# A change to a kernel

A Trainium2 kernel in raw Bass. Each change is traced through the code before it is run; then its result is given, and at the end why.

## The inputs

The reference program's inputs, by name, type and shape:

~~~text
x: float32 [3125, 256]
src: int32 [100000]
dst: int32 [100000]
edge_weight: float32 [100000]
L0_gnn_W: float32 [2, 256, 256]
L0_gnn_attn_l: float32 [2, 256]
L0_gnn_attn_r: float32 [2, 256]
L0_gnn_bias: float32 [2, 256]
L0_ffn_Wg: float32 [256, 8]
L0_ffn_bg: float32 [8]
L0_ffn_W1: float32 [8, 256, 512]
L0_ffn_b1: float32 [8, 512]
L0_ffn_W2: float32 [8, 512, 256]
L0_ffn_b2: float32 [8, 256]
L1_ffn_W_gat: float32 [256, 16]
L1_ffn_att_src: float32 [4, 4]
L1_ffn_att_dst: float32 [4, 4]
L1_ffn_b_gat: float32 [16]
L1_ffn_ln_gamma: float32 [16]
L1_ffn_ln_beta: float32 [16]
L1_ffn_W1: float32 [4, 256, 512]
L1_ffn_b1: float32 [4, 512]
L1_ffn_W2: float32 [4, 512, 256]
L1_ffn_b2: float32 [4, 256]
L1_ffn_edge_index: int32 [2, 65536]
L2_gnn_W_nb: float32 [256, 256]
L2_gnn_b_nb: float32 [256]
L2_gnn_W_self: float32 [256, 256]
L2_gnn_b_self: float32 [256]
L2_ffn_router_w1: float32 [256, 128]
L2_ffn_router_b1: float32 [128]
L2_ffn_router_w2: float32 [128, 6]
L2_ffn_router_b2: float32 [6]
L2_ffn_expert_w1: float32 [6, 256, 256]
L2_ffn_expert_b1: float32 [6, 256]
L2_ffn_expert_w2: float32 [6, 256, 256]
L2_ffn_expert_b2: float32 [6, 256]
L2_ffn_expert_w3: float32 [6, 256, 256]
L2_ffn_expert_b3: float32 [6, 256]
L3_gnn_W: float32 [256, 8, 32]
L3_gnn_att_src: float32 [8, 32]
L3_gnn_att_dst: float32 [8, 32]
L3_gnn_bias: float32 [256]
L3_ffn_router_w: float32 [8, 256]
L3_ffn_w1: float32 [8, 256, 256]
L3_ffn_b1: float32 [8, 256]
L3_ffn_w2: float32 [8, 256, 256]
L3_ffn_b2: float32 [8, 256]
~~~

## The kernel

This version passes the check below. Parts that the changes do not touch are left out, as marked.

~~~python
from contextlib import ExitStack, contextmanager
import concourse.bass as bass
from concourse import mybir
ALU = mybir.AluOpType
ACT = mybir.ActivationFunctionType
F32 = mybir.dt.float32
I32 = mybir.dt.int32
BF16 = mybir.dt.bfloat16
U32 = mybir.dt.uint32
AX = mybir.AxisListType.X
P = 128
D = 256
KT = D // P
LN_EPS = 1e-5
SLOPE = 0.2
U = 5
# ... lines 17 to 21 left out
HALO = 64
# ... lines 23 to 37 left out
    def sb(self, name, shape, dt=F32):
        return self.stack.enter_context(self.nc.sbuf_tensor(f"{self.name}_{name}", shape, dt))
    def sem(self, name):
        s = self.nc.alloc_semaphore(f"{self.name}_{name}")
        self.sems.append(s)
        return s
# ... lines 44 to 54 left out
        sb = lambda n, shape: stack.enter_context(nc.sbuf_tensor(f"{name}_{n}", shape, F32))
# ... lines 56 to 68 left out
        self.eng, self.sem, self.n = eng, sem, 0
# ... lines 70 to 73 left out
    def add(self, ins):
        self.n += 1
        ins.then_inc(self.sem, 1)
    def join(self):
        self.eng.wait_ge(self.sem, self.n)
# ... lines 79 to 81 left out
def when(eng, c, sem, value):
    eng.wait_ge(sem, value)
    eng.sem_inc(c.passed, 1)
# ... lines 85 to 102 left out
        self.keys = nc.dram_tensor(f"{tag}_keys", (1, P * c.NT), F32, kind="Internal").ap()
        self.ranked = nc.dram_tensor(f"{tag}_ranked", (P * c.NT, 4), I32, kind="Internal").ap()
    def allot(self, st, NT):
        sb = lambda n, shape, dt=F32: st.sb(f"{self.tag}_{n}", shape, dt)
        sem = lambda n: st.sem(f"{self.tag}_{n}")
# ... lines 108 to 111 left out
        self.info, self.mine = sb("info", [P, NT, 4], I32), sb("mine", [P, NT, 4], I32)
# ... lines 113 to 120 left out
        self.at, self.at_i = sb("at", [P, NT]), sb("at_i", [P, NT], I32)
# ... lines 122 to 131 left out
        self.asked, self.filled, self.emptied = (sem(n) for n in ("asked", "filled", "emptied"))
# ... lines 133 to 135 left out
def build_graphs(nc, c, m, g, weight, weights_main, wide_row, setting, x):
    NT = c.NT
    HALF = 7
    FLIP = (2, 7)
    F, FG = m.F, g.F
# ... lines 141 to 143 left out
    first, second = (nc.dram_tensor(f"main_{n}", (P * F + HALO, 2), I32, kind="Internal").ap() for n in ("first", "second"))
    ranks = nc.dram_tensor("gate_ranks", (P * NT, 1), I32, kind="Internal").ap()
    with stage(nc, "graphs") as st:
        sb, sem = st.sb, st.sem
# ... lines 148 to 162 left out
        ordered, apart, descents = (sb(n, [P, 1]) for n in ("ordered", "apart", "descents"))
# ... lines 164 to 191 left out
        ps = c.psum
# ... lines 193 to 765 left out
def prepare(nc, c, name, src, weights, width, norm=True, bias=None, attend=None, transposed=False,
            hidden=None, rows=None, own=None, xn_rows=False, scores=None, neighbours=None, keep_xt=False, add=False, ready=None, lead=False, place=None, kept_rows=None, keep_xn=False, row_bias=None, rectify=False, plus=None, xn_to=None, ahead=None, extremes=None):
    NB = c.NT // U
    H = attend[0] if attend else 0
# ... lines 770 to 776 left out
    with stage(nc, name) as st:
        sb, sem = st.sb, st.sem
# ... lines 779 to 781 left out
        xt = sb("xt", [P, 2, U, D]) if not keep_xt else None
        out_rows = sb("rows", [P, c.NT, row_width]) if rows is not None and kept_rows is None else None
# ... lines 784 to 794 left out
        chain_sem, loaded, weighed, flipped_w = (sem(n) for n in ("chain", "loaded", "weighed", "flipped_w"))
        varied, rooted, normed, flipped, turned = (sem(n) for n in ("varied", "rooted", "normed", "flipped", "turned"))
        multiplied, taken, evacuated = (sem(n) for n in ("multiplied", "taken", "evacuated"))
        stored, spread, hidden_in, hidden_out = (sem(n) for n in ("stored", "spread", "hidden_in", "hidden_out"))
        warmed, warm = sb("warmed", [P, 1]), sem("warm")
        ps = c.psum
# ... lines 801 to 1044 left out
def count_neighbours(nc, c, name, table, base_row, counts):
    PAIRS, HI, SUBS = (c.NT + 1) // 2, c.NT, 8
# ... lines 1047 to 1053 left out
    with stage(nc, name) as st:
        sb, sem = st.sb, st.sem
# ... lines 1056 to 1063 left out
        base_f, size = sb("base_f", [1, c.NT + 1]), sb("size", [1, 2 * (PAIRS + 1)])
# ... lines 1065 to 1067 left out
        chain_sem, sized, spread, known = (sem(n) for n in ("chain", "sized", "spread", "known"))
        idx_in, taken, listed, flipped, copied = (sem(n) for n in ("idx_in", "taken", "listed", "flipped", "copied"))
        marked, used, emptied = ([sem(f"{n}_{a}") for a in "ab"] for n in ("marked", "used", "emptied"))
# ... lines 1071 to 1073 left out
        ps = c.psum
# ... lines 1075 to 1095 left out
        with nc.Block() as block:
# ... lines 1097 to 1138 left out
            def _(act):
                def copy(q):
                    when(act, c, flipped, q + 1)
                    act.activation(turned[:, bass.ds((q % 2) * (2 * P), 2 * P)], ps[:, 4, 0:2 * P], ACT.Copy).then_inc(copied, 1)
                def evict(i, s):
# ... lines 1144 to 1146 left out
                    act.activation(out, ps[:, 2 * a:2 * a + 2, 0:J * HI].rearrange("p t (d h) -> p t h d", h=HI), ACT.Copy).then_inc(emptied[a], 1)
# ... lines 1148 to 1158 left out
                with act.Fori(0, trips_n) as e:
                    when(act, c, flipped_x, e + 1)
                    act.activation(turned[:, 0:2 * P], ps[:, 4, 0:2 * P], ACT.Copy).then_inc(copied_x, 1)
            @block.tensor
            def _(pe):
# ... lines 1164 to 1166 left out
                pe.matmul(ps[:, 6, 0:(PAIRS + 1) * 3], c.ones[0:1, :], wide[:, :, :].rearrange("o i k -> o (i k)"), start=True, stop=True).then_inc(spread, 1)
# ... lines 1168 to 1193 left out
                for a in range(2):
                    pe.wait_ge(emptied[a], PAIRS * HALF + 1)
# ... lines 1196 to 1203 left out
            def _(dve):
                ch = Chain(dve, chain_sem)
                for a in range(2):
                    dve.sem_inc(emptied[a], 1)
# ... lines 1208 to 1220 left out
                dve.wait_ge(spread, 1)
# ... lines 1222 to 1275 left out
                with dve.Fori(0, trips_n) as e:
# ... lines 1277 to 1298 left out
                        ch.restart()
                    dve.sem_inc(added_x, 1)
# ... lines 1301 to 1307 stand in the diff
    NG = (c.NT + G - 1) // G
    LAST, COLS = c.NT - (NG - 1) * G, NG * G
# ... lines 1310 to 1312 left out
    assert HI == Q * QH and COLS == c.NT + 1
    with stage(nc, name) as st:
        sb, sem = st.sb, st.sem
# ... lines 1316 to 1322 stand in the diff
        upper, lower, top = (sb(n, [P, 1]) for n in ("upper", "lower", "top"))
        er, z, m, self_w, self_low = (sb(n, [P, COLS]) for n in ("er", "z", "m", "self_w", "self_low"))
        factors = sb("factors", [P, 6, COLS])
        den, ref = sb("den", [P, COLS]), sb("ref", [P, COLS])
        has, now, rden = (sb(n, [P, G]) for n in ("has", "now", "rden"))
        fade, mix = sb("fade", [P, 2, G]), sb("mix", [P, 2, G])
        warmed, warm = sb("warmed", [P, 1]), sem("warm")
# ... lines 1330 to 1338 stand in the diff
        own = own_rows[:, :].rearrange("p (t w) -> p t w", w=RW)
        half = lambda n: bass.ds(n % 2, 1)
        chunk = lambda q: w[:, q * QH:(q + 1) * QH, :].rearrange("p h d -> p (h d)")
# ... lines 1342 to 1349 stand in the diff
        def bands_of(eng):
            eng.wait_ge(known, 1)
            return eng.value_load(bands_i[0:1, 0:1], min_val=1, max_val=1 << 16)
        with nc.Block() as block:
            @block.sync
            def _(sp):
# ... lines 1356 to 1359 left out
                sp.dma_start(all_rows[:, 0:whole, :], rows[0:whole * P, :].rearrange("(t p) w -> p t w", p=P)).then_inc(loaded, 16)
                sp.dma_start(all_rows[0:c.N - whole * P, whole, :], rows[whole * P:c.N, :]).then_inc(loaded, 16)
                for q in range(Q):
                    sp.sem_inc(counts_in[q], 16)
                bands = bands_of(sp)
                with sp.Fori(0, bands) as b:
                    with sp.Fori(0, NG) as g:
                        for q in range(Q):
                            when(sp, c, weighed, (b * NG + g) * Q + (q + 1))
                            when(sp, c, counts_in[q], (b * NG + g) * 16 + 16)
                            sp.dma_start(held_of(b * NG + g, q),
                                         counts[bass.ds(g * P, P), q * (QH * W):(q + 1) * (QH * W)]).then_inc(counts_in[q], 16)
            @block.gpsimd
# ... lines 1373 to 1409 stand in the diff
                    act.activation(fade[:, :, :], fade[:, :, :], ACT.Exp).then_inc(scaled, 1)
                def older(b, g, size):
                    when(act, c, factored, b * NG + g + 1)
                    for k in range(size):
# ... lines 1414 to 1429 stand in the diff
                    for k in range(2):
                        when(act, c, apart, b * 2 + k + 1)
                        part = factors[:, 2:6, :] if k == 0 else factors[:, 0:2, :]
# ... lines 1433 to 1440 stand in the diff
                        group(b, g)
                    group(b, NG - 1, last=True)
                    fades(b, NG - 1)
                    older(b, NG - 1, LAST)
# ... lines 1445 to 1462 stand in the diff
                        when(pe, c, finished, n + 1)
                    when(pe, c, weighed, n * Q + (q + 1) + 2 * Q)
# ... lines 1465 to 1490 stand in the diff
                    group(b, NG - 1, last=True)
            @block.vector
            def _(dve):
                ch = Chain(dve, chain_sem)
                dve.memset(warmed[:, :], 0.0).then_inc(warm, 1)
                ch.add(dve.memset(all_rows[:, whole, :], 0.0))
                ch(dve.memset(all_el[:, whole:whole + 1], 0.0))
                dve.sem_inc(cleared, 1)
                dve.sem_inc(weighed, 2 * Q)
                dve.sem_inc(joined, 2)
# ... lines 1501 to 1529 left out
                if clear:
                    dve.wait_ge(emptied, 1)
                bands = dve.value_load(bands_i[0:1, 0:1], min_val=1, max_val=1 << 16)
                def within(flags, distance):
                    ch(dve.tensor_scalar(flags, distance, upper[:, :], None, ALU.is_le))
                    ch.add(dve.scalar_tensor_tensor(flags, distance, lower[:, :], flags, ALU.is_gt, ALU.mult))
                def arguments(b):
# ... lines 1537 to 1539 left out
                    ch.add(dve.tensor_scalar(factors[:, B, :], z[:, :], KEPT, 0.0, ALU.mult, ALU.min))
                    ch.add(dve.tensor_scalar(factors[:, DD, :], z[:, :], -KEPT, 0.0, ALU.mult, ALU.min))
                    ch(dve.tensor_scalar(factors[:, SA, :], own_far[:, :], upper[:, :], 0.0, ALU.subtract, ALU.min))
                    ch(dve.tensor_scalar(factors[:, SC, :], factors[:, SA, :], SLOPE, None, ALU.mult))
                    dve.sem_inc(apart, 1)
                    within(own_inside[:, :], own_far[:, :])
                    when(dve, c, raised, b * 2 + 1)
                    ch.add(dve.tensor_tensor(self_w[:, :], factors[:, SA, :], factors[:, B, :], ALU.mult))
# ... lines 1548 to 1554 stand in the diff
                    ch(dve.tensor_scalar(factors[:, C, :], factors[:, A, :], SLOPE, None, ALU.mult))
                    dve.sem_inc(apart, 1)
                    within(inside[:, :], far[:, :])
                    when(dve, c, raised, b * 2 + 2)
# ... lines 1559 to 1565 stand in the diff
                        dve.tensor_tensor(chunk(q), chunk(q), low_of(n * Q + q), ALU.max).then_inc(joined, 1)
                        return
# ... lines 1568 to 1574 stand in the diff
                    when(dve, c, joined, n * Q + (q + 3))
                    when(dve, c, counts_in[q], n * 16 + 32)
                    dve.tensor_tensor(chunk(q), chunk(q), held_of(n, q), ALU.mult).then_inc(weighed, 1)
                def compare(b, g, size):
# ... lines 1579 to 1586 stand in the diff
                    ch(dve.tensor_tensor(fade[:, 1, 0:size], m[:, mine], now_, ALU.subtract))
                    ch.add(dve.tensor_scalar(fade[:, :, :], fade[:, :, :], 0.0, None, ALU.min))
                    ch(dve.tensor_copy(ref[:, mine], now_))
                    dve.sem_inc(lowered, 1)
                def factor(b, g, size):
                    n = b * NG + g
# ... lines 1593 to 1625 stand in the diff
                    weigh(b, g, 4)
                with dve.Fori(0, bands) as b:
                    ch.restart()
                    arguments(b)
                    group(b, 0, first=True)
# ... lines 1631 to 1634 left out
                    compare(b, NG - 1, LAST)
                    factor(b, NG - 1, LAST)
                    blend(b, NG - 1, LAST)
# ... lines 1638 to 1641 left out
def attend_features(nc, c, name, counts, base_row, rows, own, neighbours, ends, out):
    HI, G, Q = c.NT, 2, 5
    QH, W = HI // Q, G * P
    NG = (c.NT + G - 1) // G
# ... lines 1646 to 1648 left out
    state = nc.dram_tensor(f"{name}_state", (NG * G * P, ST), F32, kind="Internal").ap()
    with stage(nc, name) as st:
        sb, sem = st.sb, st.sem
# ... lines 1652 to 1657 left out
        diag = dist[:, 0:1, :].rearrange("p o (k n) -> p (o k) n", n=P)
# ... lines 1659 to 1661 left out
        levels, level, turnover, cut = (sb(n, [P, k]) for n, k in (("levels", 1), ("level", 1), ("turnover", 1), ("cut", 2)))
        seen, mine = sb("seen", [P, 2, G, ST]), sb("mine", [P, 2, G, D])
        top, scale, whole_sum, has = sb("top", [P, G, D]), sb("scale", [P, G, D]), sb("sums", [P, G, 2 * D]), sb("has", [P, G, D])
# ... lines 1665 to 1669 left out
        ended, flipped, gapped, gap_flipped, squared, spread = (sem(n) for n in ("ended", "flipped", "gapped", "gap_flipped", "squared", "spread"))
        deep, deepened = sem("deep"), sem("deepened")
        apart, raised, ready, multiplied = (sem(n) for n in ("apart", "raised", "ready", "multiplied"))
        leading, high_part, rest, mid_part, cast, chosen = (sem(n) for n in ("leading", "high_part", "rest", "mid_part", "cast", "chosen"))
        seen_in, lowered, scaled, finished, stored = (sem(n) for n in ("seen_in", "lowered", "scaled", "finished", "stored"))
        ps = c.psum
        def bands_of(eng):
            eng.wait_ge(known, 1)
            return eng.value_load(bands_i[0:1, 0:1], min_val=1, max_val=1 << 16)
# ... lines 1679 to 1685 left out
        with nc.Block() as block:
            @block.sync
            def _(sp):
                def rows_back(q):
                    last = min((q + 1) * QH, whole)
                    for k, target in enumerate((score_rows, feature_rows)):
                        sp.dma_start(target[:, q * QH:last, :],
                                     rows[q * QH * P:last * P, k * D:(k + 1) * D].rearrange("(t p) w -> p t w", p=P)).then_inc(rows_in[q], 16)
# ... lines 1694 to 1701 left out
                bands = bands_of(sp)
                with sp.Fori(0, bands) as b:
                    def loads(b, g, n):
                        for q in range(Q):
                            n = (b * NG + g) * Q + q
                            when(sp, c, cast, n + 1)
                            sp.dma_start(stage_of(n), counts[bass.ds(g * P, P), q * (QH * W):(q + 1) * (QH * W)]).then_inc(counts_in[q], 16)
# ... lines 1709 to 1715 left out
            def _(pool):
                pool.wait_ge(begun, 16)
                pool.sem_inc(finished, 2)
                bands = bands_of(pool)
# ... lines 1720 to 1731 left out
            def _(act):
# ... lines 1733 to 1735 left out
                bands = bands_of(act)
                with act.Fori(0, bands) as b:
                    def parts(q):
                        span = slice(q * QH, (q + 1) * QH)
                        when(act, c, leading, b * Q + (q + 1))
                        act.activation(table[:, 0, span, :], whole_rows[:, :, :], ACT.Copy).then_inc(high_part, 1)
                        when(act, c, rest, b * Q + (q + 1))
                        act.activation(table[:, 1, span, :], whole_rows[:, :, :], ACT.Copy).then_inc(mid_part, 1)
                        if q + 1 < Q:
                            when(act, c, apart, b * Q + (q + 2))
                            act.activation(dist[:, :, :], dist[:, :, :], ACT.Exp).then_inc(raised, 1)
                    def counted(g, q):
                        n = (b * NG + g) * Q + q
                        when(act, c, counts_in[q], (b * NG + g) * 16 + 16)
                        act.activation(stage_of(n), stage_of(n), ACT.Relu, scale=-1.0, bias=cut[:, 0:1]).then_inc(chosen, 1)
                        when(act, c, multiplied, n + 1)
                        when(act, c, chosen, n + 1)
                        act.activation(count[:, q * QH:(q + 1) * QH, :].rearrange("p h d -> p (h d)"), stage_of(n), ACT.Relu,
                                       scale=-1.0, bias=cut[:, 1:2]).then_inc(cast, 1)
                    when(act, c, apart, b * Q + 1)
                    act.activation(dist[:, :, :], dist[:, :, :], ACT.Exp).then_inc(raised, 1)
# ... lines 1757 to 1759 left out
                    def group(b, g, n):
# ... lines 1761 to 1765 left out
                        act.activation(scale[:, 0:n, :], scale[:, 0:n, :], ACT.Exp).then_inc(scaled, 1)
# ... lines 1767 to 1776 left out
            def _(pe):
                pe.sem_inc(multiplied, Q)
                pe.wait_ge(deep, 1)
                pe.matmul(ps[:, 7, 0:1], c.ones[0:1, :], deepest[:, 1:2], start=True, stop=True).then_inc(deepened, 1)
# ... lines 1781 to 1786 left out
                pe.transpose(ps[0:1, 5, 0:P], gap[:, 0:1], c.ident[:, :]).then_inc(gap_flipped, 1)
                pe.wait_ge(squared, 1)
                pe.matmul(ps[:, 6, 0:D], c.ones[:, :], diag[:, :, :].rearrange("p k n -> p (k n)"), start=True, stop=True).then_inc(spread, 1)
                bands = bands_of(pe)
                with pe.Fori(0, bands) as b:
                    def products(b, g, n):
                        for q in range(Q):
# ... lines 1794 to 1804 left out
                            ins.then_inc(multiplied, 1)
                    groups(pe, b, products)
            @block.vector
            def _(dve):
# ... lines 1809 to 1849 left out
                dve.wait_ge(spread, 1)
# ... lines 1851 to 1857 left out
                bands = dve.value_load(bands_i[0:1, 0:1], min_val=1, max_val=1 << 16)
                over = lambda tile, n: tile.unsqueeze(1).broadcast_to([P, n, D])
                with dve.Fori(0, bands) as b:
                    ch.restart()
                    def differences(q):
                        mine = score_rows[:, q * QH:(q + 1) * QH, :]
# ... lines 1864 to 1938 left out
def attend_heads_beside_experts(nc, c, name, table, base_row, rows, H, bias, tiny, router, w_in, b_in, w_out, b_out, out):
    DH = D // H
    VW = H * (DH + 1)
    RW = D + H
    E, HT = w_in.shape[0], w_in.shape[2] // P
    G = 4
    SIZES = (1,) + (G,) * ((c.NT - 1) // G)
# ... lines 1946 to 1948 left out
    with stage(nc, name) as st:
        sb, sem = st.sb, st.sem
# ... lines 1951 to 1962 left out
        xt = sb("xt", [P, G, KT, P])
# ... lines 1964 to 1974 left out
        ps = c.psum
# ... lines 1976 to 1978 left out
        def tiles(eng, tile, step):
# ... lines 1980 to 1993 left out
            last = len(SIZES) - 1
# ... lines 1995 to 2002 left out
        with nc.Block() as block:
# ... lines 2004 to 2150 left out
            def _(dve):
# ... lines 2152 to 2161 left out
                spread = lambda ap, n: ap.unsqueeze(2).broadcast_to([P, H, n])
# ... lines 2163 to 2292 left out
def attend_beside_experts(nc, c, name, table, base_row, step_rows, rows, own_rows, bias, tiny, place, agg, ahead, y):
    H, DH = 4, 4
    VW = H * DH
    RW = VW + 2 * H
    E, HT = ahead.E, ahead.HT
    C = U
# ... lines 2299 to 2304 left out
    by_gate = nc.dram_tensor(f"{name}_by_gate", (c.NT * P, VW), F32, kind="Internal").ap()
    with stage(nc, name) as st:
        sb, sem = st.sb, st.sem
# ... lines 2308 to 2327 left out
        shifted, weighed, closed, kept, placed = (sem(n) for n in ("shifted", "weighed", "closed", "kept", "placed"))
        product, hidden, used, emptied, y_out = (sem(n) for n in ("product", "hidden", "used", "emptied", "y_out"))
        ps = c.psum
        xt = c.xt[:, :].rearrange("p (t k n) -> p t k n", k=KT, n=P)
# ... lines 2332 to 2566 left out
def combine(nc, c, name, y, E):
    C = U
# ... lines 2569 to 2571 left out
        sb, sem = st.sb, st.sem
# ... lines 2573 to 2605 left out
class WeightRows:
    def __init__(self, st, c, setting, t, room=ENTRY):
        sb = st.sb
# ... lines 2609 to 2612 left out
        self.at, self.at_i = sb("set_at", [P, 1]), sb("set_at_i", [P, 1], I32)
# ... lines 2614 to 2617 left out
        self.last = setting.entries.shape[0] - 1
# ... lines 2619 to 2629 left out
    def clear(self, dve, ch):
        c, t, at, at_i = self.c, self.t, self.at, self.at_i
# ... lines 2632 to 2688 left out
def gate(nc, c, name, E, mode, agg=None, gamma=None, beta=None):
    NT = c.NT
    with stage(nc, name) as st:
        sb, sem = st.sb, st.sem
# ... lines 2693 to 2695 left out
        if agg is not None:
            W = 16
# ... lines 2698 to 2703 left out
        with nc.Block() as block:
# ... lines 2705 to 2710 left out
            def _(dve):
                ch = Chain(dve, chain_sem)
                if agg is not None:
                    a3 = agg[:, :].rearrange("p (t w) -> p t w", w=16)
                    sp16 = lambda ap: ap.unsqueeze(2).broadcast_to([P, NT, 16])
                    across = lambda ap: ap.unsqueeze(1).broadcast_to([P, NT, 16])
# ... lines 2717 to 2787 left out
def route_experts(nc, c, name, E, two_softmax, func, layers, routed, done, setting=None):
    inner, (w_last, b_last) = layers[:-1], layers[-1]
    C = 2
    W = C * P
    NT, NL = c.NT, len(inner)
# ... lines 2793 to 2797 left out
    Q, PART, HI = 2 * NT, 10, C * (most + 1)
# ... lines 2799 to 2801 left out
    with stage(nc, name) as st:
        sb, sem = st.sb, st.sem
# ... lines 2804 to 2813 left out
        xin, xt, y = sb("xin", [P, C, D]), sb("xt", [P, KT, W]), sb("y", [P, C, D])
# ... lines 2815 to 2817 left out
        to, none, later = (sb(n, [P, HI]) for n in ("to", "none", "later"))
# ... lines 2819 to 2824 left out
        marked, scaled, joined, pointed, finished = (sem(n) for n in ("marked", "scaled", "joined", "pointed", "finished"))
# ... lines 2826 to 2832 left out
        ps = c.psum
# ... lines 2834 to 2848 left out
        with nc.Block() as block:
# ... lines 2850 to 2969 left out
            def _(dve):
# ... lines 2971 to 3029 left out
                for k in range(PARTS):
                    mine = slice(k * PART, (k + 1) * PART)
                    if k >= 2:
                        dve.wait_ge(joined, k - 1)
# ... lines 3034 to 3041 left out
                dve.wait_ge(joined, PARTS)
# ... lines 3043 to 3095 left out
                for t in range(NT if two_softmax else 0):
# ... lines 3097 to 3099 left out
                    for weight, rows in ((w1, c.xt), (w2, got)):
                        mine = rows[:, t * D:(t + 1) * D]
                        ch(dve.scalar_tensor_tensor(target, mine, weight[:, t:t + 1], target, ALU.mult, ALU.add))
                ch.join()
def gnn_transformer_kernel(nc, a, out):
    c = Core()
    c.N = a["x"].shape[0]
    c.NT = -(-c.N // P)
    NT = c.NT
    rows_of = lambda w: nc.dram_tensor(f"rows_{w}_{nc.next_id()}", (c.N, w), F32, kind="Internal").ap()
    own_of = lambda w: nc.dram_tensor(f"own_{w}_{nc.next_id()}", (NT * P, w), F32, kind="Internal").ap()
# ... lines 3111 to 3114 left out
    with ExitStack() as ctx:
        def sb(name, shape, dt=F32):
            return ctx.enter_context(nc.sbuf_tensor(name, shape, dt))
        c.x = sb("x", [P, NT * D])
        c.xt = sb("xt", [P, NT * D])
# ... lines 3120 to 3123 left out
        c.ident, c.before, c.ones = sb("ident", [P, P]), sb("before", [P, P]), sb("ones", [P, P])
# ... lines 3125 to 3127 left out
        c.psum = ctx.enter_context(nc.psum_tensor("ps", [P, 8, 512], F32))
# ... lines 3129 to 3133 left out
        c.first = sb("first", [P, 2, 2])
        wide_row = sb("wide_row", [1, 1], I32)
        table_main = nc.dram_tensor("table_main", (blocks_of(E_main, in_main) * P * in_main[0], 1), I32, kind="Internal").ap()
        counts = nc.dram_tensor("counts", (-(-NT // 2) * P, NT * 2 * P), F32, kind="Internal").ap()
# ... lines 3138 to 3143 left out
        entries_of = lambda name, F: nc.dram_tensor(name, (P * F // SLOTS, ENTRY), I32, kind="Internal").ap()
        entries_main, weights_main, entries_gate = (entries_of(*v) for v in (("entries_main", F_main), ("weights_main", F_main), ("entries_gate", F_gate)))
        with stage(nc, "begin") as st:
            counted, filled = (st.sem(n) for n in ("counted", "filled"))
            ids_i = st.sb("ids_i", [P, NT], I32)
            with nc.Block() as block:
# ... lines 3150 to 3156 left out
                def _(pool):
                    pool.iota(iota_i[:, :], pattern=[[1, D]], base=0, channel_multiplier=0).then_inc(counted, 1)
                    pool.iota(ids_i[:, :], pattern=[[P, NT]], base=0, channel_multiplier=1).then_inc(counted, 1)
                    pool.memset(c.ident[:, :], 0.0).then_inc(filled, 1)
                    pool.memset(c.before[:, :], 1.0).then_inc(filled, 1)
                    pool.wait_ge(filled, 2)
                    pool.affine_select(out=c.ident[:, :], in_=c.ident[:, :], compare_op=ALU.not_equal, fill=1.0,
                                       base=0, pattern=[[-1, P]], channel_multiplier=1)
                    pool.affine_select(out=c.before[:, :], in_=c.before[:, :], compare_op=ALU.is_gt, fill=0.0,
                                       base=0, pattern=[[1, P]], channel_multiplier=-1)
        setting.entries, setting.weights = entries_main, weights_main
        gate_src, gate_dst = a["L1_ffn_edge_index"][0, :], a["L1_ffn_edge_index"][1, :]
        main_graph = Graph(nc, c, "main", a["dst"], a["src"], E_main, F_main, 14, NT, table_main, base_main, entries_main, in_main)
        gate_graph = Graph(nc, c, "gate", gate_dst, gate_src, E_gate, F_gate, 16, 2 * NT, table_gate, base_gate, entries_gate, in_gate, steps_gate)
# ... lines 3171 to 3183 stand in the diff
        y = nc.dram_tensor("l1_y", (4, NT * P, D), F32, kind="Internal").ap()
        rows, own = rows_of(16 + 8), own_of(16 + 8)
        flat = lambda v: v.rearrange("h d -> (h d)")
# ... lines 3187 to 3195 left out
        rows, own = rows_of(2 * D), own_of(2 * D)
        with nc.sbuf_tensor("l2_ends", [P, 2, D], F32) as ends:
            prepare(nc, c, "l2p", c.x, (a["L2_gnn_W_self"], a["L2_gnn_W_nb"]), 2 * D, transposed=True,
                    bias=[(0, a["L2_gnn_b_self"]), (D, a["L2_gnn_b_nb"])], rows=rows, own=own, xn_rows=True, neighbours=c.xt, extremes=ends)
# ... lines 3200 to 3205 left out
        rows = rows_of(D + 8)
# ... lines 3207 to 3226 left out
~~~

## The check

Each version is built for the chip and then run in the instruction-level simulator with its race detector on. The run must end, and the outputs must be finite and agree with the reference within bounds. A version can fail by a data race, a semaphore race, a deadlock, NaN or inf, wrong values, a read of memory that it has not written, or a refusal by the build. The simulator fills memory that was never written with NaN and refuses most reads of bytes that still belong to an earlier tile.

## Change 1, to the kernel above

~~~diff
--- before.py
+++ after.py
@@ -1301,7 +1301,7 @@
                     when(dve, c, settled, e + 2)
                     ch(dve.tensor_copy(where_i[:, :], where[:, :]))
                     dve.sem_inc(told, 1)
-def attend_dense(nc, c, name, counts, rows, own_rows, out, clear):
+def attend_dense(nc, c, name, counts, rows, own_rows, out, clear, per_tile):
     RW = D + 2
     HI, G, Q = c.NT, 2, 5
     QH, W = HI // Q, G * P
@@ -1316,7 +1316,10 @@
         all_rows, all_el = sb("all_rows", [P, HI, RW]), sb("all_el", [P, HI])
         held = sb("held", [P, 2, HI, W])
         w, low = sb("w", [P, HI, W]), sb("low", [P, 2, QH * W])
-        diag, self_d = sb("diag", [P, 2 * G, P]), sb("self_d", [P, G, P])
+        diag = sb("diag", [P, 2 * G, P])
+        tall, across = sb("tall", [2 * COLS, P]), sb("across", [P, 2, 2, W])
+        rows_turned, rows_out, rows_kept, across_in = (sem(n) for n in ("rows_turned", "rows_out", "rows_kept", "across_in"))
+        own_mix, all_den = sb("own_mix", [P, G]), sb("all_den", [P, G])
         far, own_far, inside, own_inside, under = (sb(n, [P, COLS]) for n in ("far", "own_far", "inside", "own_inside", "under"))
         ends, ends_t, ends_d, spans = sb("ends", [P, 2]), sb("ends_t", [2, 1]), sb("ends_d", [2, 2]), sb("spans", [P, 3])
         gap, bands_i = sb("gap", [1, 1]), sb("bands_i", [1, 1], I32)
@@ -1330,9 +1333,9 @@
         chain_sem, cleared, loaded, known = (sem(n) for n in ("chain", "cleared", "loaded", "known"))
         counts_in = [sem(f"counts_in_{q}") for q in range(Q)]
         ended, ended_t, ended_d, el_in = sem("ended"), sem("ended_t"), sem("ended_d"), sem("el_in")
-        apart, raised, selfed, cut, emptied = (sem(n) for n in ("apart", "raised", "selfed", "cut", "emptied"))
-        diagonal, spread, selves, lifted, joined = (sem(n) for n in ("diagonal", "spread", "selves", "lifted", "joined"))
-        weighed, multiplied, summed = (sem(n) for n in ("weighed", "multiplied", "summed"))
+        apart, raised, cut, emptied = (sem(n) for n in ("apart", "raised", "cut", "emptied"))
+        diagonal, spread, lifted, joined = (sem(n) for n in ("diagonal", "spread", "lifted", "joined"))
+        weighed, multiplied = (sem(n) for n in ("weighed", "multiplied"))
         lowered, scaled, factored, faded, finished = (sem(n) for n in ("lowered", "scaled", "factored", "faded", "finished"))
         ps = c.psum
         A, C, B, DD, SA, SC = range(6)
@@ -1342,8 +1345,9 @@
         low_of = lambda n: low[:, half(n), :].rearrange("p o n -> p (o n)")
         low_at = lambda n, h: low[:, half(n), h * W:(h + 1) * W].rearrange("p o n -> p (o n)")
         held_of = lambda n, q: held[:, half(n), q * QH:(q + 1) * QH, :].rearrange("p o h d -> p (o h d)")
-        spread_of = lambda n, a, b: ps[:, bass.ds(4 + n % 2, 1), a:b].rearrange("p o n -> p (o n)")
-        spread_too = lambda n: ps[:, bass.ds(6 + n % 2, 1), 0:W].rearrange("p o n -> p (o n)")
+        spread_now, spread_too = ps[:, 4, :], ps[:, 6, 0:W]
+        spread_of = lambda n, which, first: (spread_now[:, which * W:(which + 1) * W] if first else
+                                             across[:, bass.ds(n % 2, 1), which, :].rearrange("p o n -> p (o n)"))
         sums_of = lambda n, k, size: ps[:, bass.ds((n % 2) * G + k, 1), 0:size].rearrange("p o n -> p (o n)")
         dens_of = lambda n, size: ps[:, bass.ds((n % 2) * G, size), D:D + 1].rearrange("p k n -> p (k n)")
         out_of = lambda g, k: out[:, bass.ds((g * G + k) * D, D)]
@@ -1373,37 +1377,47 @@
             def _(pool):
                 if clear:
                     pool.memset(out[:, :], 0.0).then_inc(emptied, 1)
+                bands = bands_of(pool)
+                with pool.Fori(0, bands) as b:
+                    when(pool, c, rows_kept, b * 16 + 16)
+                    with pool.Fori(1, NG) as g:
+                        n = b * NG + g
+                        when(pool, c, weighed, n * Q + Q)
+                        when(pool, c, lifted, n * Q - (Q - 1))
+                        pool.dma_start(across[:, bass.ds(n % 2, 1), :, :].rearrange("p o k w -> p (o k) w"),
+                                       bass.AP(per_tile.tensor, g * W, [[0, P], [COLS * P, 2], [1, W]])).then_inc(across_in, 16)
             @block.scalar
             def _(act):
                 act.wait_ge(warm, 1)
                 act.activation(warmed[:, :], warmed[:, :], ACT.Exp)
                 bands = bands_of(act)
-                def diagonals(b, g):
+                def diagonals(b):
+                    for k in range(G):
+                        act.activation(diag[:, k, :], c.ident[:, :], ACT.Copy, scale=factors[:, B, k:k + 1])
+                    for k in range(G):
+                        ins = act.activation(diag[:, G + k, :], c.ident[:, :], ACT.Copy, scale=factors[:, DD, k:k + 1])
+                    ins.then_inc(diagonal, 1)
+                def keep_rows(b):
+                    when(act, c, rows_turned, b + 1)
+                    when(act, c, rows_kept, b * 16)
+                    act.activation(tall[:, :], ps[0:2 * COLS, 5, 0:P], ACT.Copy).then_inc(rows_out, 1)
+                    when(act, c, rows_out, b + 1)
+                    act.dma_start(per_tile.rearrange("(r p) -> r p", p=P), tall[:, :]).then_inc(rows_kept, 16)
+                def lift(b, g, q, first):
                     n = b * NG + g
-                    when(act, c, spread, n + 1)
-                    for k in range(G):
-                        act.activation(diag[:, k, :], c.ident[:, :], ACT.Copy, scale=factors[:, B, bass.ds(g * G + k, 1)])
-                    for k in range(G):
-                        ins = act.activation(diag[:, G + k, :], c.ident[:, :], ACT.Copy, scale=factors[:, DD, bass.ds(g * G + k, 1)])
-                    ins.then_inc(diagonal, 1)
-                def own_diagonals(b, g, size):
-                    when(act, c, summed, b * NG + g + 1)
-                    for k in range(size):
-                        ins = act.activation(self_d[:, k, :], c.ident[:, :], ACT.Copy, scale=self_w[:, bass.ds(g * G + k, 1)])
-                    ins.then_inc(selves, 1)
-                def lift(b, g, q):
-                    n = b * NG + g
-                    if q == 0:
-                        when(act, c, spread, n + 2)
+                    if q == 0 and first:
+                        when(act, c, spread, b + 1)
+                    if q == 0 and not first:
+                        when(act, c, across_in, (b * (NG - 1) + g) * 16)
                     when(act, c, joined, n * Q + (q + 1))
                     for h in range(QH):
                         at = q * QH + h
-                        ins = act.activation(low_at(n * Q + q, h), spread_of(n, W, 2 * W), ACT.Copy, scale=factors[:, C, at:at + 1])
+                        ins = act.activation(low_at(n * Q + q, h), spread_of(n, 1, first), ACT.Copy, scale=factors[:, C, at:at + 1])
                     if q not in BY_VECTOR:
                         when(act, c, multiplied, n * Q + (q + 1))
                         for h in range(QH):
                             at = q * QH + h
-                            ins = act.activation(w[:, at, :], spread_of(n, 0, W), ACT.Copy, scale=factors[:, A, at:at + 1])
+                            ins = act.activation(w[:, at, :], spread_of(n, 0, first), ACT.Copy, scale=factors[:, A, at:at + 1])
                     ins.then_inc(lifted, 1)
                 def fades(b, g):
                     when(act, c, lowered, b * NG + g + 1)
@@ -1414,16 +1428,13 @@
                         ins = act.activation(out_of(g, k), out_of(g, k), ACT.Copy, scale=mix[:, 0, k:k + 1])
                     ins.then_inc(faded, 1)
                 def group(b, g, first=False, last=False):
-                    lift(b, g, 0)
-                    lift(b, g, 1)
-                    lift(b, g, 2)
-                    if not last:
-                        diagonals(b, g + 1)
-                    lift(b, g, 3)
+                    lift(b, g, 0, first)
+                    lift(b, g, 1, first)
+                    lift(b, g, 2, first)
+                    lift(b, g, 3, first)
                     if not first:
                         fades(b, g - 1)
-                    lift(b, g, 4)
-                    own_diagonals(b, g, LAST if last else G)
+                    lift(b, g, 4, first)
                     if not first:
                         older(b, g - 1, G)
                 with act.Fori(0, bands) as b:
@@ -1433,8 +1444,8 @@
                         act.activation(part, part, ACT.Exp).then_inc(raised, 1)
                         if k == 0:
                             when(act, c, raised, b * 2 + 1)
-                            diagonals(b, 0)
-                    when(act, c, selfed, b + 1)
+                            diagonals(b)
+                            keep_rows(b)
                     when(act, c, cut, b + 1)
                     group(b, 0, first=True)
                     with act.Fori(1, NG - 1) as g:
@@ -1445,18 +1456,17 @@
             @block.tensor
             def _(pe):
                 pe.sem_inc(multiplied, Q)
-                pe.sem_inc(spread, 1)
-                pe.sem_inc(summed, 1)
                 pe.wait_ge(ended, 1)
                 pe.transpose(ps[0:2, 7, 0:P], ends[:, :], c.ident[:, :]).then_inc(ended_t, 1)
                 pe.wait_ge(ended_d, 1)
                 pe.matmul(ps[:, 7, P:P + 2], c.ones[0:2, :], ends_d[:, :], start=True, stop=True).then_inc(ended_t, 1)
                 bands = bands_of(pe)
-                def spreads(b, g):
-                    n = b * NG + g
-                    when(pe, c, diagonal, n + 1)
-                    pe.matmul(spread_of(n, 0, 2 * W), c.ones[:, :], diag[:, :, :].rearrange("p k n -> p (k n)"), start=True, stop=True)
-                    pe.matmul(spread_too(n), c.ones[:, :], diag[:, 0:G, :].rearrange("p k n -> p (k n)"), start=True, stop=True).then_inc(spread, 1)
+                def spreads(b):
+                    when(pe, c, raised, b * 2 + 1)
+                    pe.transpose(ps[0:2 * COLS, 5, 0:P], factors[:, B:DD + 1, :].rearrange("p k t -> p (k t)"), c.ident[:, :]).then_inc(rows_turned, 1)
+                    when(pe, c, diagonal, b + 1)
+                    pe.matmul(spread_now, c.ones[:, :], diag[:, :, :].rearrange("p k n -> p (k n)"), start=True, stop=True)
+                    pe.matmul(spread_too, c.ones[:, :], diag[:, 0:G, :].rearrange("p k n -> p (k n)"), start=True, stop=True).then_inc(spread, 1)
                 def products(b, g, q, size):
                     n = b * NG + g
                     if q == 0:
@@ -1465,26 +1475,17 @@
                     for k in range(size):
                         for h in range(QH):
                             at = q * QH + h
-                            ins = pe.matmul(sums_of(n, k, D + 1), w[:, at, k * P:(k + 1) * P], all_rows[:, at, 1:RW], start=(at == 0), stop=False)
+                            ins = pe.matmul(sums_of(n, k, D + 1), w[:, at, k * P:(k + 1) * P], all_rows[:, at, 1:RW], start=(at == 0), stop=(at == HI - 1))
                     ins.then_inc(multiplied, 1)
-                def own_products(b, g, size):
-                    n = b * NG + g
-                    when(pe, c, selves, n + 1)
-                    for k in range(size):
-                        ins = pe.matmul(sums_of(n, k, D + 1), self_d[:, k, :], own_rows[:, bass.ds((g * G + k) * RW + 1, D + 1)], start=False, stop=True)
-                    ins.then_inc(summed, 1)
                 def group(b, g, last=False):
                     size = LAST if last else G
                     products(b, g, 0, size)
                     products(b, g, 1, size)
-                    if not last:
-                        spreads(b, g + 1)
                     products(b, g, 2, size)
                     products(b, g, 3, size)
                     products(b, g, 4, size)
-                    own_products(b, g, size)
                 with pe.Fori(0, bands) as b:
-                    spreads(b, 0)
+                    spreads(b)
                     pe.wait_ge(loaded, 32)
                     with pe.Fori(0, NG - 1) as g:
                         group(b, g)
@@ -1548,7 +1549,6 @@
                     ch(dve.tensor_tensor(self_low[:, :], factors[:, SC, :], factors[:, DD, :], ALU.mult))
                     ch(dve.tensor_tensor(self_w[:, :], self_w[:, :], self_low[:, :], ALU.max))
                     ch(dve.tensor_tensor(self_w[:, :], self_w[:, :], own_inside[:, :], ALU.mult))
-                    dve.sem_inc(selfed, 1)
                     dve.wait_ge(el_in, 32)
                     ch(dve.tensor_scalar(far[:, 0:HI], all_el[:, :], spans[:, 0:1], None, ALU.subtract))
                     ch(dve.tensor_scalar(factors[:, A, :], far[:, :], upper[:, :], 0.0, ALU.subtract, ALU.min))
@@ -1559,7 +1559,7 @@
                     ch.join()
                     ch(dve.tensor_tensor(factors[:, A:C + 1, :], factors[:, A:C + 1, :], inside[:, :].unsqueeze(1).broadcast_to([P, 2, COLS]), ALU.mult))
                     dve.sem_inc(cut, 1)
-                def join(b, g, q):
+                def join(b, g, q, first):
                     n = b * NG + g
                     when(dve, c, lifted, n * Q + (q + 1))
                     if q not in BY_VECTOR:
@@ -1568,7 +1568,7 @@
                     when(dve, c, multiplied, n * Q + (q + 1))
                     for h in range(QH):
                         at = q * QH + h
-                        ins = dve.scalar_tensor_tensor(w[:, at, :], spread_too(n), factors[:, A, at:at + 1], low_at(n * Q + q, h), ALU.mult, ALU.max)
+                        ins = dve.scalar_tensor_tensor(w[:, at, :], spread_too if first else spread_of(n, 0, False), factors[:, A, at:at + 1], low_at(n * Q + q, h), ALU.mult, ALU.max)
                     ins.then_inc(joined, 1)
                 def weigh(b, g, q):
                     n = b * NG + g
@@ -1579,8 +1579,9 @@
                     n = b * NG + g
                     mine = bass.ds(g * G, size)
                     has_, now_ = has[:, 0:size], now[:, 0:size]
-                    when(dve, c, summed, n + 2)
-                    ch(dve.tensor_scalar(has_, dens_of(n, size), 0.0, 0.5, ALU.is_gt, ALU.subtract))
+                    when(dve, c, multiplied, n * Q + 2 * Q)
+                    ch(dve.tensor_tensor(all_den[:, 0:size], dens_of(n, size), self_w[:, mine], ALU.add))
+                    ch(dve.tensor_scalar(has_, all_den[:, 0:size], 0.0, 0.5, ALU.is_gt, ALU.subtract))
                     ch(dve.scalar_tensor_tensor(now_, has_, -2.0 * START, m[:, mine], ALU.mult, ALU.min))
                     ch(dve.tensor_tensor(now_, now_, ref[:, mine], ALU.max))
                     ch.add(dve.tensor_tensor(fade[:, 0, 0:size], ref[:, mine], now_, ALU.subtract))
@@ -1593,33 +1594,38 @@
                     mine = bass.ds(g * G, size)
                     when(dve, c, scaled, n + 1)
                     ch.add(dve.tensor_tensor(mix[:, 0, 0:size], den[:, mine], fade[:, 0, 0:size], ALU.mult))
-                    ch(dve.tensor_tensor(mix[:, 1, 0:size], dens_of(n, size), fade[:, 1, 0:size], ALU.mult))
+                    ch(dve.tensor_tensor(mix[:, 1, 0:size], all_den[:, 0:size], fade[:, 1, 0:size], ALU.mult))
                     ch(dve.tensor_tensor(den[:, mine], mix[:, 0, 0:size], mix[:, 1, 0:size], ALU.add))
                     ch(dve.tensor_scalar(rden[:, 0:size], den[:, mine], 1e-37, None, ALU.max))
                     ch(dve.reciprocal(rden[:, 0:size], rden[:, 0:size]))
                     ch.add(dve.tensor_tensor(mix[:, 0, 0:size], mix[:, 0, 0:size], rden[:, 0:size], ALU.mult))
                     ch(dve.tensor_tensor(mix[:, 1, 0:size], fade[:, 1, 0:size], rden[:, 0:size], ALU.mult))
                     dve.sem_inc(factored, 1)
+                    ch.add(dve.tensor_tensor(own_mix[:, 0:size], self_w[:, mine], mix[:, 1, 0:size], ALU.mult))
                 def blend(b, g, size):
                     when(dve, c, faded, b * NG + g + 1)
                     for k in range(size):
                         ch.add(dve.scalar_tensor_tensor(out_of(g, k), sums_of(b * NG + g, k, D), mix[:, 1, k:k + 1], out_of(g, k), ALU.mult, ALU.add))
                     ch.join()
+                    for k in range(size):
+                        mine = own_rows[:, bass.ds((g * G + k) * RW + 1, D)]
+                        ch.add(dve.scalar_tensor_tensor(out_of(g, k), mine, own_mix[:, k:k + 1], out_of(g, k), ALU.mult, ALU.add))
+                    ch.join()
                     dve.sem_inc(finished, 1)
                 def group(b, g, first=False):
                     ch.restart()
-                    join(b, g, 0)
-                    join(b, g, 1)
+                    join(b, g, 0, first)
+                    join(b, g, 1, first)
                     weigh(b, g, 0)
-                    join(b, g, 2)
+                    join(b, g, 2, first)
                     weigh(b, g, 1)
                     if not first:
                         compare(b, g - 1, G)
-                    join(b, g, 3)
+                    join(b, g, 3, first)
                     weigh(b, g, 2)
                     if not first:
                         factor(b, g - 1, G)
-                    join(b, g, 4)
+                    join(b, g, 4, first)
                     weigh(b, g, 3)
                     if not first:
                         blend(b, g - 1, G)
@@ -3171,13 +3177,14 @@
         build_graphs(nc, c, main_graph, gate_graph, a["edge_weight"].bitcast(I32), weights_main, wide_row, setting, a["x"])
         by_block = lambda w: w.rearrange("(k p) n -> p k n", p=P)
         count_neighbours(nc, c, "count", table_main, base_main, counts)
+        per_tile = nc.dram_tensor("l0_per_tile", (2 * (NT + 1) * P,), F32, kind="Internal").ap()
         for l in range(2):
             rows = rows_of(D + 2)
             with nc.sbuf_tensor(f"own_rows_{l}", [P, NT * (D + 2)], F32) as own_rows:
                 prepare(nc, c, f"l0p{l}", c.xt if l else c.x, by_block(a["L0_gnn_W"][l]), D, norm=(l == 0), rectify=(l == 1),
                         attend=(1, a["L0_gnn_attn_l"][l], a["L0_gnn_attn_r"][l]), rows=rows, lead=True, kept_rows=own_rows,
                         row_bias=a["L0_gnn_bias"][l])
-                attend_dense(nc, c, f"l0a{l}", counts, rows, own_rows, c.xt, l == 0)
+                attend_dense(nc, c, f"l0a{l}", counts, rows, own_rows, c.xt, l == 0, per_tile)
         prepare(nc, c, "l0f", c.x, by_block(a["L0_ffn_Wg"]), 8, plus=c.xt, bias=[(0, a["L0_ffn_bg"])], scores=c.lg, keep_xn=True, xn_to=routed)
         route_experts(nc, c, "l0e", 8, False, ACT.Gelu, [(a["L0_ffn_W1"], a["L0_ffn_b1"]), (a["L0_ffn_W2"], a["L0_ffn_b2"])], routed, done,
                       setting=setting)
~~~

### Trace

1. The hunks, in order.
   - `attend_dense` gains `per_tile`.
   - `self_d` goes. `tall`, `across`, `own_mix`, `all_den` and the semaphores `rows_turned`, `rows_out`, `rows_kept`, `across_in` come. `selfed`, `selves`, `summed` go.
   - `spread_of` becomes PSUM bank 4 for the first group and `across` slot n%2 otherwise; `spread_too` is bank 6.
   - Pool loads `across` from DRAM per group.
   - ACT builds diagonals once per band, copies bank 5 into `tall` and stores it to `per_tile`.
   - PE transposes two rows of `factors` into bank 5 and spreads once per band; own products go.
   - DVE adds the own term to `all_den` and in `blend`.
   - The caller allocates `per_tile`.

2. Sizes. `COLS == c.NT + 1` and `HI == Q * QH` with Q=5 make NT an odd multiple of 5. `SIZES = (1,) + (G,) * ((c.NT - 1) // G)` with G=4 fits 25 (1+24) and not 15. With NT=25: COLS=26, NG=13, LAST=1, QH=5, W=256. `tall` is [52,128], under 128 partitions.
   Space: `self_d` frees 1024 bytes; `across` takes 4096, `tall` 512, the small tiles 16. Growth is about 3.6 KB. The large printed tiles (x, xt, own_rows, all_rows, held, w, low) come to 189,840 bytes. Hidden tiles keep the total from being formed; the usable size is about 208 KiB (212,992), so the growth seems to fit but is not proved.

3. Layout of `per_tile`. A, C, B, DD are 0 to 3, so `factors[:, B:DD+1, :]` is [128, 2, 26]. Flattened, row r=k*26+t. The transpose gives 52×128, and the store puts element (k,t,p) at k*3328+t*128+p. The load reads offset g*256 with steps [0,P],[3328,2],[1,256]. For g=1 that is tiles 2 and 3; for g=12 tiles 24 and 25, ending at 3328 exactly. `which` 0 is B and 1 is DD, as in `spread_now`, where diag's first two blocks are B. Column 25 is written, since `z[:, :]` covers all COLS in the B and DD instructions. The layout holds.

4. Band start. ACT increments `raised` to 2b+1 after the Exp on factors 2..5. PE waits that, transposes to bank 5, `rows_turned`=b+1, then waits `diagonal` b+1. ACT runs `diagonals(b)` before `keep_rows`, so neither waits on the other in a circle. `keep_rows` waits `rows_turned` b+1 and `rows_kept` b*16, writes `tall`, waits `rows_out` b+1, then issues the DMA. So the store reads finished bytes, and in band 1 the copy cannot overwrite `tall` under the old store.

5. Can two loads share `across_in` in flight, so that 16 is met by a mixture? The Trainium skill on DMA warns of exactly that with one semaphore for several DMAs. The pool waits `lifted >= n*Q - (Q-1)` = (n-1)*5+1. n=1: 1, the first lift of group 0. n=2: 6, the first lift of group 1, which itself waited `across_in` 16. n=12: 56, the first lift of group 11, which waited 176. For b=1, g=1: n=14, 66 is the first lift of the new band's group 0, after group 12 waited 192. The ACT wait there is (12+1)*16=208. One load is in flight at a time, so the count is unambiguous.

6. Is a slot overwritten while being read? Slot n%2 was last used by group n-2 at the latest. `weighed` starts at 10; the wait n*5+5 needs 10+(n-1)*5, all of group n-2 weighed. n=1: 10, initial. n=2: 15, group 0. `weigh` waits `joined >= n*Q+q+3`, with `joined` starting at 2, so every DVE read of that slot has finished. ACT's reads end before the (n-1) lift counted by `lifted`, since ACT is a strict FIFO and that increment fires at a later completion. At a band edge n runs on: 14 and 12 share slot 0, and group 12 is covered by 75. Covered.

7. First reads of a slot: ACT waits `across_in` at q=0; DVE `join` waits `lifted` n*Q+q+1, so it follows ACT. The DVE operands are across, a pointer from `factors` and `low`, all SBUF from partition 0, so no quadrant mismatch.

8. Does the DRAM store of band 1 race with loads of band 0? ACT's lift of group 12 waited `across_in` 192, all twelve loads, before the band-1 store. The second layer reuses `per_tile`, but all traffic of the first was waited on before its stage could end.

9. Cycles: lift of group g needs the load, which needs group g-2 weighed and the first lift of g-1. DVE's group g-2 depends on earlier groups only. No cycle. The first load needs `rows_kept` 16 and `lifted` 1, and group 0 takes its spread from PSUM.

10. Banks. Sums use 0 to 3; ACT reads 4; DVE reads 6 only for the first group; ACT reads 5. In band 1, PE's rewrite of bank 5 follows `raised`, issued by ACT after its earlier copy. Bank 4 is rewritten after `diagonal`, behind all lifts. Bank 6 follows `apart` through `raised`, which DVE signals after its joins. No collision.

11. Removed `summed`. `multiplied` starts at 5; after group n it is 5+(n+1)*5 = n*5+10, the value in `when(dve, c, multiplied, n * Q + 2 * Q)`. n=0: 10. All products are done before the denominator is read. `finished` still guards bank reuse. `stop=(at == HI - 1)` closes each group; the PSUM page says `last_mm` has no observable effect.

12. Own term. Formerly columns 1..D+1 of `own_rows` were multiplied by the self weight; the last column feeds the denominator, so `all_den` adds `self_w`, assuming that column is one. Its writer is in `prepare`'s omitted lines. `blend` adds the D feature columns times self_w*mix1, the same algebra. `tensor_tensor` has one PSUM input, as the rule requires. `own_rows` ends at 24*258+257 = 6449 of 6450. Pad rows already entered the old matmul, so NaN there would have shown.

13. Is `own_mix` read before it lands? It is issued with `ch.add` in `factor` without a join. `blend` runs `ch.join()` after its first loop, before reading `own_mix`. `out_of` is likewise joined between the two additions, and again before `finished`. `selfed` guarded only ACT's reads of `self_w`, which are gone; the DVE order is chained.

14. Weighing: the riskiest new access is the pool's rewrite of an `across` slot with a shared semaphore, closed by `when(pool, c, lifted, n * Q - (Q - 1))` with the `weighed` wait. Remaining doubt is SBUF room and the omitted column of ones. The forecast is that the version passes.

Verdict before the run: it passes the check (chance of passing: 83 in 100).

### Result

The version passed the check. It also gave the right result on a Trainium2 chip.

## Why change 1 passed

A near version failed with a semaphore race:

~~~text
SemaphoreRace: Pool (I-5693) increments semaphore 104:l0a0_across_in from 16 to 32 and is not ordered after Activation (I-5993)'s wait for it >= 16, which can be met by Pool (I-5693) (incremented it to 16) and also by this update: on hardware the wait may pass after either.
~~~

From that version to this one:

~~~diff
--- before.py
+++ after.py
@@ -1384,4 +1384,5 @@
                         n = b * NG + g
                         when(pool, c, weighed, n * Q + Q)
+                        when(pool, c, lifted, n * Q - (Q - 1))
                         pool.dma_start(across[:, bass.ds(n % 2, 1), :, :].rearrange("p o k w -> p (o k) w"),
                                        bass.AP(per_tile.tensor, g * W, [[0, P], [COLS * P, 2], [1, W]])).then_inc(across_in, 16)
~~~

The riskiest place is the pool's prefetch into `across`, where every load increments the single semaphore `across_in` by 16. ACT waits for `(b * (NG - 1) + g) * 16`.

With only `when(pool, c, weighed, n * Q + Q)`, the load for n=2 needs `weighed` 15, that is, group 0 weighed. That requires neither the first load to have completed nor ACT to have passed its wait for 16 in group 1. The second load could therefore add to the semaphore while that wait was still open and the first load's increment was not yet complete.

The near version's message says this: Pool's increment from 16 to 32 "is not ordered after" Activation's wait for >= 16, which either update can meet.

The added line `when(pool, c, lifted, n * Q - (Q - 1))` asks for 6 at n=2. ACT gives the sixth `lifted` at the end of its first lift of group 1, after `when(act, c, across_in, (b * (NG - 1) + g) * 16)` has passed at 16. So each load is issued only after the preceding load's wait has passed.

The rule is in the message. The Trainium skill's DMA page gives the hardware reason: DMAs in flight on one semaphore can fill each other's counts. Slot reuse is held separately by the `weighed` wait.

The trace in hindsight. The forecast was right. Step 5 decided it: it asked the question that the near version failed on and closed it with the right line and counts (1, 6, 56, 66). Step 2 inferred NT=25 from another function's `SIZES` and left the space total open; the pass settles that the build had room. Step 12 assumed the column of ones, whose writer is left out; the pass supports it for the tested inputs. Step 13's chaining rests partly on left-out `Chain` lines.

To carry over. When a loop's DMA loads share one semaphore and each load has its own rising wait value, check that each later load is issued only after the earlier one has completed or the consumer has passed its wait for it; a wait that protects only the buffer slot may not order this.
